# A change to a kernel

A Trainium2 kernel in raw Bass. Each change is traced through the code before it is run; then its result is given, and at the end why.

## The inputs

From the reference program:

~~~python
kernel_name = 'mk_perceiver_d2_seqx_r4_d91a01'
~~~

The reference program's inputs, by name, type and shape:

~~~text
x: float32 [2, 64, 256]
ctx_2048: float32 [2, 1024, 512]
L0_xattn_Wq: float32 [256, 1024]
L0_xattn_Wkv: float32 [512, 2048]
L0_xattn_null_kv: float32 [2, 64]
L0_xattn_Wout: float32 [1024, 256]
L0_xattn_ln_scale: float32 [256]
L0_xattn_ln_bias: float32 [256]
L0_attn_Wq: float32 [256, 256]
L0_attn_Wk: float32 [256, 256]
L0_attn_Wv: float32 [256, 256]
L0_attn_Wo: float32 [256, 256]
L0_attn_bo: float32 [256]
L0_attn_ln_g: float32 [256]
L0_attn_ln_b: float32 [256]
L0_attn_q_gamma: float32 [64]
L0_attn_k_gamma: float32 [64]
L0_ffn_gate_w1: float32 [256, 256]
L0_ffn_gate_b1: float32 [256]
L0_ffn_gate_w2: float32 [8, 256]
L0_ffn_gate_b2: float32 [8]
L0_ffn_W1: float32 [1024, 256]
L0_ffn_b1: float32 [1024]
L0_ffn_W2: float32 [256, 1024]
L0_ffn_b2: float32 [256]
L0_ffn_TW1: float32 [8, 1024, 256]
L0_ffn_Tb1: float32 [8, 1024]
L0_ffn_TW2: float32 [8, 256, 1024]
L0_ffn_Tb2: float32 [8, 256]
L1_xattn_w_qkv: float32 [768, 256]
L1_xattn_w_proj: float32 [256, 256]
L1_xattn_b_proj: float32 [256]
L1_attn_norm_w: float32 [256]
L1_attn_in_w: float32 [1288, 256]
L1_attn_conv_w: float32 [768, 4]
L1_attn_conv_b: float32 [768]
L1_attn_dt_bias: float32 [8]
L1_attn_A_log: float32 [8]
L1_attn_D_param: float32 [8]
L1_attn_gnorm_w: float32 [512]
L1_attn_out_w: float32 [256, 512]
L1_attn_scorer_w1: float32 [64, 256]
L1_attn_scorer_w2: float32 [1, 64]
L1_attn_summ_w: float32 [64, 256]
L1_attn_q_w: float32 [64, 256]
L1_attn_k_w: float32 [64, 64]
L1_attn_v_w: float32 [256, 64]
L1_attn_gate_w: float32 [256, 512]
L1_ffn_W1: float32 [8, 256, 1024]
L1_ffn_b1: float32 [8, 1024]
L1_ffn_W2: float32 [8, 1024, 256]
L1_ffn_b2: float32 [8, 256]
L1_ffn_Wr: float32 [256, 8]
L1_ffn_br: float32 [8]
~~~

## The kernel

This version passes the check below. Parts that the changes do not touch are left out, as marked.

~~~python
from contextlib import ExitStack
import concourse.bass as bass
import numpy as np
from concourse import mybir
ALU = mybir.AluOpType
ACT = mybir.ActivationFunctionType
F32 = mybir.dt.float32
F32R = mybir.dt.float32r
AX_X = mybir.AxisListType.X
P = 128
B, NQ, DIM = 2, 64, 256
TOK = B * NQ
NCTX, CTX = 1024, 512
KT = DIM // P
# ... lines 15 to 18 left out
PAIRS = H0 // 2
HA = 4
F, E = 1024, 8
FT = F // P
H1, DH1 = 16, 16
DIN, DST, NH, HD = 512, 128, 8, 64
CONV, TAPS = DIN + 2 * DST, 4
CHT = CONV // P
XST = DIN // P
# ... lines 28 to 34 stand in the diff
UNIT = 2048
TERMS = ((0, 0), (0, 1), (1, 0))
UNITS = (["wq", "wk0", "wk1", "wv0", "wv1", "wout", "att", "f1b"] + [f"f1e{e}" for e in range(E)]
         + ["f2b"] + [f"f2e{e}" for e in range(E)] + ["xat", "mb1", "mb2", "mb3"]
         + [f"m1e{e}" for e in range(E)] + [f"m2e{e}" for e in range(E)])
SPLIT = [u for u in UNITS if u[:3] in ("f1e", "f2b", "f2e", "m1e", "m2e")]
RELEASE = {u: n + 1 for n, u in enumerate([u for u in UNITS if u not in SPLIT])}
HALF, SLOTS = UNIT // 2, 4
# ... lines 43 to 87 left out
NCONST = _lay(CONST, [("ident", P), ("neghalf", 1), ("ones", P), ("same", P), ("causal", P), ("tie", P), ("neg", P),
                      ("hmask", 8), ("dec", E), ("fold", NQ), ("headof", 2), ("sum4", 2 * 32),
                      ("ownhead", 32)])
NCOLS = _lay(COLS, [("gate_b1", KT), ("conv_w", CHT * TAPS), ("conv_b", CHT), ("nk", 1), ("gw2", KT * E),
                    ("wr", KT * E), ("D", DIN // P), ("gnorm_w", DIN // P)])
NVECS = _lay(VECS, [("ln_scale", DIM), ("ln_bias", DIM), ("ln_g", DIM), ("ln_b", DIM), ("bo", DIM),
                    ("qk_gamma", 2 * DH0), ("gate_b2", E), ("nv", DH0), ("b_proj", DIM), ("norm_w", DIM),
                    ("dt_bias", NH), ("A_log", NH), ("sw2", SD), ("br", E)])
BIAS1, BIAS2 = (0, F), (F, F + DIM)
BIAS_AT = (0, 32, 64)
NROWS = F + DIM
# ... lines 99 to 109 left out
def plan_places():
    last, plan = {}, []
    def put(unit, place, after=None):
        need = []
        before = last.get(place)
        if before in SPLIT:
# ... lines 116 to 128 left out
    for n, unit in enumerate(units[:freed]):
        place = cycle[n % len(cycle)]
        put(unit, place, after="wout" if n < len(cycle) else None)
    for n in range(NC):
        put(units[freed + n], NR + NA + NB + n, after="xat")
    for n, unit in enumerate(units[freed + NC:]):
# ... lines 135 to 137 left out
PLACE = {unit: place for unit, place, _ in PLAN}
LANDED = {unit: 16 * sum(1 for _, q, _ in PLAN[:n + 1] if q == place) for n, (unit, place, _) in enumerate(PLAN)}
def bc(ap, axis, n):
    shape = list(ap.shape)
    shape.insert(axis, n)
    return ap.unsqueeze(axis).to_broadcast(shape)
def cut(base, at, *free):
    n = 1
    for f in free:
        n *= f
    ap = base[:, at:at + n]
    if len(free) == 1:
        return ap
    axes = "abcd"[:len(free)]
    return ap.rearrange(f"p ({' '.join(axes)}) -> p {' '.join(axes)}", **dict(zip(axes, free)))
ONCE = {
# ... lines 154 to 169 stand in the diff
        def sb(name, *free):
            return stack.enter_context(nc.sbuf_tensor(name, [P, *free], F32))
        names = {}
        def ev(name):
            if name not in names:
                names[name] = stack.enter_context(nc.semaphore(name))
            return names[name]
        ticked = {kind: [] for kind in ONCE}
        def made(name):
            kind = next(k for k, results in ONCE.items() if name in results)
            return ev(kind), ONCE[kind].index(name) + 1
        def tick(name):
            kind = next(k for k, results in ONCE.items() if name in results)
            ticked[kind].append(name)
            assert ticked[kind] == ONCE[kind][:len(ticked[kind])], "ONCE is not in the program's order"
            return ev(kind), 1
# ... lines 186 to 203 left out
        pbuf = sb("pbuf", 4 * 1152)
        work = sb("work", PAIRS * TOK)
# ... lines 206 to 208 left out
        BR = stack.enter_context(nc.sbuf_tensor("bias_rows", [P, NROWS + P], F32R))
# ... lines 210 to 212 left out
        xT = sb("xT", KT, TOK)
        vsb = sb("vsb", DIM)
        small = sb("small", 320)
        def c_(name):
            return const[:, CONST[name][0]:CONST[name][1]]
# ... lines 218 to 229 left out
        ident = c_("ident")
        cw = p_("conv_w").rearrange("p (t k) -> p t k", t=CHT)
        W = [stack.enter_context(nc.psum_tensor(f"W{n}", [P, 1024], F32)) for n in range(4)]
        def bank(n):
            return W[n // 2][:, 512 * (n % 2):512 * (n % 2) + 512]
        st6, mv = cut(small, 0, 6), cut(small, 6, 2)
        ve, rstd = cut(small, 8, 1), cut(small, 9, 1)
        ve2, rstd2 = cut(small, 300, 2), cut(small, 302, 2)
        mx = cut(small, 10, 2)
        zs = cut(small, 12, 2)
        stat = cut(small, 16, ROWT, 2)
        null_s = cut(small, 48, B * PAIRS)
        negm = cut(small, 64, B * PAIRS)
        rinv0, w_null = cut(small, 80, ROWT), cut(small, 96, ROWT)
        ssq, rqk = cut(small, 112, 8), cut(small, 120, 8)
        smax, ssum, srec = cut(small, 128, 4), cut(small, 132, 4), cut(small, 136, 4)
        hmean = cut(small, 140, KT, B)
        gmix = cut(small, 144, B, E)
        selfmax = cut(small, 176, B * PAIRS)
        z1 = cut(small, 192, B * PAIRS, 2)
        z1s, rinv1 = cut(small, 224, B * PAIRS), cut(small, 240, B * PAIRS)
# ... lines 251 to 257 stand in the diff
        hmask = cut(small, 310, 2)
        top = scr[:, UNIT:]
        op = [cut(top, 1024 * n, CT, 4, NQ) for n in range(2)]
        oT0 = cut(top, 2048, PAIRS, TOK)
        probs0 = cut(pbuf, 0, 2, NCTX)
        stage = [cut(top, 3072, CHUNK), cut(pbuf, 2048, CHUNK)] \
            + [cut(fixed, PLACE["wv0"] * UNIT + n * CHUNK, CHUNK) for n in range(2)] \
            + [cut(pbuf, 3072, CHUNK), cut(work, 0, CHUNK)]
        QF = cut(work, 0, PAIRS, TOK)
        NVL = cut(vsb, 0, 2, DH0)
        DW = [cut(hn, P * n, 2, NQ) for n in range(2)]
        gatew = cut(pbuf, 4096, KT, DIM)
# ... lines 270 to 276 left out
        U = cut(work, 0, F)
        HG, HM = cut(pbuf, 0, KT, TOK), cut(pbuf, 256, KT, B * E)
        G3T = BR[:, NROWS:]
        rows_raw = cut(pbuf, 2048, NROWS)
        G3, M3 = cut(pbuf, 1024, 96), cut(pbuf, 1024, 64)
        gtok, mask = G3[:, 0:E + 1], M3[:, 0:E]
        def w_slot(part, p):
            n = p % SLOTS
            return WH[:, n, :] if part == 0 else (WL01[:, n, :] if n < 2 else WL23[:, n - 2, :])
# ... lines 286 to 292 left out
        ROWSUM = [cut(work, 512 * i, 4, B, NQ) for i in range(KT)]
        RB, OT1 = cut(xn, 0, KT, TOK), cut(hn, 0, KT, TOK)
        probs1 = cut(pbuf, 0, 4, 1152)
        XP, C1 = cut(scr, 0, CHT - XST, B, PAD), cut(scr, 832, XST, TOK)
        XC, TH = cut(scr, 1600, CHT, TOK), cut(scr, 2368, CHT, TOK)
        ZS, ZT = cut(scr, 3136, DIN), cut(scr, 3648, DIN)
        DTX = cut(scr, 4672, DIN)
        EX, MT = cut(pbuf, 0, NH, TOK), cut(pbuf, 1024, NH, TOK)
        YA, YSQ = cut(pbuf, 2048, XST, TOK), cut(scr, 3648, XST, TOK)
# ... lines 302 to 310 stand in the diff
            uses67 += [("op_sb", CT * g + c) for c in range(CT)] + [("oT_sb", g)]
        def bank67(kind, n):
            return bank(6 + uses67.index((kind, n)) % 2)
        def q_keys(j, b):
            return W[QK_SET[j]][:, :].rearrange("p (h c b q) -> p c h b q", h=2, c=CT, b=B)[:, :, :, b, :]
        def q_raw(j):
            at = PLACE["wq" if j < PAIRS // 2 else "wk0"] * UNIT + (j % (PAIRS // 2)) * CT * P
            return cut(fixed, at, CT, 2, NQ)
        def q_split(part, j):
            return QP[part][:, :, j, :].rearrange("p c (h q) -> p c h q", h=2)
        def chunk_of(n, part):
            k = n % 4
            return CXT[part][:, k, :] if n % 8 < 4 else CXN[part][:, 2 * k:2 * k + 2, :]
# ... lines 324 to 336 left out
        def _(sync):
            sync.dma_start(x[:, :], x_in).then_inc(ev("x_in"), 16)
            first = CONST["ones"][0]
# ... lines 340 to 347 left out
            def load_keys(half, done):
                part = slice(half * HALF, (half + 1) * HALF)
                sync.dma_start(unit("wk0")[:, part], units_in[UNITS.index("wk0")][:, part]).then_inc(ev(done), 16)
# ... lines 351 to 359 left out
            for n in range(3, len(PLAN)):
# ... lines 361 to 369 left out
                if PLAN[n][0] == "xat":
                    sync.wait_ge(ev("y_ps"), 1)
                    for at in BIAS_AT[0:2]:
                        for raw, (lo, hi) in ((work, BIAS1), (xn, BIAS2)):
# ... lines 374 to 379 left out
        def _(pool):
# ... lines 381 to 387 left out
            def keep_w(part, p):
                if part == 0:
# ... lines 390 to 399 left out
            for n in range(N_RSQRT):
# ... lines 401 to 403 left out
                pool.tensor_tensor(dst, src, c_("neghalf").to_broadcast([P, wide]), ALU.pow)\
# ... lines 405 to 425 left out
                if n == 8:
                    pool.memset(M3, 0.0).then_inc(ev("m3_zero"), 1)
# ... lines 428 to 430 left out
                if n == 6:
# ... lines 432 to 438 left out
                    for n, (raw, (lo, hi)) in enumerate(((work, BIAS1), (xn, BIAS2))):
                        for m, at in enumerate(BIAS_AT[0:2]):
# ... lines 441 to 455 left out
        def _(act):
            turned = [0]
            def keep_xT(ps):
                turned[0] += 1
                act.wait_ge(ev("xT_ps"), turned[0])
                act.copy(xT[:, :, :], ps[:, 0:DIM].rearrange("p (k t) -> p k t", k=KT)).then_inc(ev("xT_sb"), 1)
            def keep_w_hi(u, halves=(0, 1)):
                for p in [half_of(u, n) for n in halves]:
                    act.wait_ge(ev(f"place{PLACE[u]}"), LANDED[u])
                    act.wait_ge(ev(slot_free(p)[0]), slot_free(p)[1])
                    act.copy(w_slot(0, p), half_in(p)).then_inc(ev(hi_done(p)[0]), 1)
# ... lines 467 to 479 left out
            def keep_hi(n):
# ... lines 481 to 485 left out
                act.copy(chunk_of(n, 0), stage_of(n)).then_inc(ev("ctx_hi"), 1)
# ... lines 487 to 490 left out
            def keep_q(j):
                act.wait_ge(ev("qp_ps"), j + 1)
                act.copy(q_raw(j), q_keys(j, 1)).then_inc(ev("q_raw"), 1)
                act.copy(q_split(0, j), q_keys(j, 0)).then_inc(ev("qh_sb"), 1)
            def keep_first_q():
                act.wait_ge(ev("qp_ps"), 1)
                act.copy(q_split(0, 0), q_keys(0, 0)).then_inc(ev("qh_sb"), 1)
# ... lines 498 to 500 left out
                act.copy(q_raw(0), q_keys(0, 1)).then_inc(ev("q_raw"), 1)
            def keep_q_hi(j):
                act.wait_ge(ev("sim_done"), j + 1)
                act.wait_ge(ev("q_raw"), j + 1)
                act.copy(q_split(0, j), q_raw(j)).then_inc(ev("qh_sb"), 1)
# ... lines 506 to 519 left out
            def softmax0(r):
# ... lines 521 to 523 left out
                act.activation(probs0[:, r % 2, :], W[r % 2][:, :], ACT.Exp, bias=negm[:, r:r + 1],
                               accum_out=stat[:, r, 1:2]).then_inc(ev("exp_done"), 1)
# ... lines 526 to 550 left out
            keep_xT(bank(1))
# ... lines 552 to 554 left out
            act.copy(QR, bank(3)[:, 0:DIM]).then_inc(*tick("qr_sb"))
            act.activation(SQ[:, 1], bank(3)[:, 0:DIM], ACT.Square).then_inc(*tick("sqq_ready"))
            act.wait_ge(*made("vA_ps"))
            act.copy(vsb[:, :], bank(6)[:, 0:DIM])
            act.copy(VSW, bank(7)[:, 0:DIM]).then_inc(ev("v_sb"), 1)
            act.wait_ge(*made("qTA_ps"))
            act.copy(QKT[:, 0:2], bank(4)[:, 0:DIM].rearrange("p (t m) -> p t m", t=2)).then_inc(*tick("qTA_sb"))
            act.wait_ge(*made("kTA_ps"))
            act.copy(QKT[:, 2:4], bank(5)[:, 0:DIM].rearrange("p (t m) -> p t m", t=2)).then_inc(*tick("kTA_sb"))
            act.wait_ge(*made("simA_max"))
            act.activation(SA, SA, ACT.Exp, scale=DH0 ** -0.5).then_inc(*tick("simA_exp"))
            keep_w_hi("f1e0", [0])
            act.wait_ge(*made("ptA_ps"))
            act.copy(PTA, bank(5)[:, 0:DIM].rearrange("p (t m) -> p t m", t=2)).then_inc(*tick("ptA_sb"))
            keep_xT(bank(0))
            keep_w_hi("f1e0", [1])
            keep_xT(bank(0))
# ... lines 572 to 574 left out
            for o in range(KT):
                act.activation(HG[:, o, :], bank(1)[:, o * P:(o + 1) * P], ACT.Relu, bias=p_("gate_b1")[:, o:o + 1])\
# ... lines 577 to 579 left out
            for e in range(E):
                for b in range(B):
                    act.mul(XS[0][:, e, :, b * NQ:(b + 1) * NQ], xT[:, :, b * NQ:(b + 1) * NQ], gmix[:, b, e:e + 1])\
# ... lines 583 to 585 left out
                if e == 2:
                    act.wait_ge(ev("gT_ps"), 1)
                    act.copy(G3T[0:96, :], bank(3)[0:96, 0:TOK]).then_inc(*tick("gT_sb"))
# ... lines 589 to 594 left out
            for k in range(KT):
                w = unit("xat")[:, k * 768:k * 768 + 512].rearrange("p (j d) -> p j d", d=32)
                ins = act.copy(WDUP[:, k].rearrange("p n m (j u d) -> p (n m j) u d", j=2, u=2), bc(w, 2, 2))
            ins.then_inc(*tick("xat_dup"))
            act.activation(z1[:, 0, 0:1], c_("neghalf"), ACT.Exp)
            keep_xT(bank(4))
            act.wait_ge(*made("k1_ps"))
            act.copy(K1, bank(7).rearrange("p (m t) -> p m t", m=4)).then_inc(*tick("k1_sb"))
            def keep_own(b, jp):
# ... lines 604 to 607 left out
                act.copy(SELF[:, b].rearrange("p (m j) q -> p m j q", j=2)[:, :, jp, :],
# ... lines 609 to 613 left out
            for r in range(ROWT + 2):
                if r >= 2:
                    q = r - 2
                    for n, (t, bk) in enumerate(((0, 4), (6, 7))):
# ... lines 618 to 620 left out
                        act.copy(PT1[q % 2][:, t:t + 3, :], bank(bk)[:, 0:3 * P].rearrange("p (t m) -> p t m", t=3))\
                            .then_inc(ev("pt1_sbA"), 1)
                if r < ROWT:
# ... lines 624 to 628 left out
                    act.activation(probs1[:, r % 4, 0:NCTX], W[r % 2][:, :], ACT.Exp, bias=negm[:, m:m + 1],
                                   accum_out=z1[:, m, 0:1])
                    if r == 1:
                        act.wait_ge(ev("self_sb"), 4)
                    act.activation(probs1[:, r % 4, NCTX + NQ * b:NCTX + NQ * (b + 1)], SELF[:, b, j, :], ACT.Exp,
                                   bias=negm[:, m:m + 1], accum_out=z1[:, m, 1:2]).then_inc(ev("exp1_done"), 1)
                    if r == 0:
                        act.wait_ge(*made("v1_ps"))
                        act.copy(vsb[:, :], bank(4)[:, 0:DIM]).then_inc(ev("v_sb"), 1)
                        keep_own(1, 0)
            for i in range(KT):
                act.wait_ge(*made(f"rb{i}_ps"))
                act.copy(RB[:, i, :], bank(RB_BANK[i])[:, 0:TOK]).then_inc(*tick(f"rb{i}_sb"))
            act.activation(expA, v_("A_log"), ACT.Exp).then_inc(*tick("expA"))
            for i in range(CHT - XST):
                for k in range(TAPS):
                    act.mul(DIAG[:, i, k, :], ident, cw[:, XST + i, k:k + 1])
                act.mul(DIAG[:, i, TAPS, :], ident, p_("conv_b")[:, XST + i:XST + i + 1])
            for t in range(XST):
                ins = act.mul(DIAG_D[:, t, :], ident, p_("D")[:, t:t + 1])
            ins.then_inc(*tick("diag_ready"))
            keep_xT(bank(0))
            act.wait_ge(*made("dtn_ready"))
            act.activation(dte, dtn, ACT.Exp).then_inc(*tick("dte"))
            act.wait_ge(*made("dte"))
            act.activation(dte, dte, ACT.Ln, bias=1.0).then_inc(*tick("dtl"))
            for t in (2, 3):
                act.wait_ge(ev("raw_ps"), t + 2)
                act.activation(C1[:, t, :], bank(RAW_BANK[t])[:, 0:TOK], ACT.Identity, bias=p_("conv_b")[:, t:t + 1],
                               scale=cw[:, t, TAPS - 1:TAPS]).then_inc(ev("tap3"), 1)
            act.activation(spare, c_("neghalf"), ACT.Exp)
            act.wait_ge(*made("cums_ps"))
            act.copy(cums, bank(4)[:, 0:NH]).then_inc(*tick("cums"))
            act.wait_ge(*made("cums"))
            def decays(hf):
                act.wait_ge(*made(f"decay{hf}_ps"))
                for h in range(4 * hf, 4 * hf + 4):
                    ex = act.activation(EX[:, h, :], W[1][:, h * TOK:(h + 1) * TOK], ACT.Exp, bias=cums[:, h:h + 1])
                ex.then_inc(*tick(f"ex{hf}_ready"))
            def conv_tanh(pair):
                act.wait_ge(ev("conv_done"), pair + 1)
                act.activation(TH[:, 2 * pair:2 * pair + 2, :], C1[:, 2 * pair:2 * pair + 2, :], ACT.Tanh, scale=0.5)\
# ... lines 671 to 674 left out
            act.wait_ge(*made("conv45_ps"))
            act.activation(TH[:, XST:, :], bank(5)[:, 0:2 * TOK].rearrange("p (t m) -> p t m", t=2), ACT.Tanh, scale=0.5)\
                .then_inc(*tick("th45"))
            conv_tanh(1)
            act.wait_ge(*made("z_ps"))
            act.activation(ZT, bank(4), ACT.Tanh, scale=0.5).then_inc(*tick("z_tanh"))
            for hf in range(2):
                act.wait_ge(*made(f"ya{hf}_ready"))
# ... lines 683 to 715 stand in the diff
            hidden(1, ACT.Gelu, "m2e1")
            keep_w_hi("m2e1", [1])
            for e in range(2, E):
                keep_w_hi(f"m2e{e}")
        @block.vector
        def _(dve):
            steps, asked, given = [0], [0], [0]
            def step(ins):
                steps[0] += 1
                ins.then_inc(ev("vector_step"), 1)
                dve.wait_ge(ev("vector_step"), steps[0])
# ... lines 727 to 784 left out
            def softmax0(r):
                dve.wait_ge(ev("sim_done"), r + 1)
                step(dve.tensor_reduce(mx[:, r % 2:r % 2 + 1], W[r % 2][:, :], AX_X, ALU.max))
# ... lines 788 to 802 left out
            def null_probs(g):
# ... lines 804 to 808 left out
                dve.tensor_tensor(DW[g % 2], bc(c_("fold"), 1, 2), bc(w_null[:, 2 * g:2 * g + 2], 2, NQ), ALU.mult)\
# ... lines 810 to 814 left out
            for r in range(ROWT + 1):
# ... lines 816 to 822 left out
                if r == 2:
                    dve.wait_ge(ev("vecs_in"), 16)
                    dve.tensor_tensor(NVL, bc(v_("nv"), 1, 2), bc(c_("headof"), 2, DH0), ALU.mult).then_inc(*tick("nv_ready"))
# ... lines 826 to 855 left out
            step(dve.tensor_reduce(ssq[:, 0:HA], SQ[:, 0].rearrange("p (h d) -> p h d", h=HA), AX_X, ALU.add))
# ... lines 857 to 862 left out
            step(dve.tensor_reduce(ssq[:, HA:], SQ[:, 1].rearrange("p (h d) -> p h d", h=HA), AX_X, ALU.add))
            rsqrt(dve.tensor_scalar(ssq[:, HA:], ssq[:, HA:], 1.0 / DH0, 1e-16, ALU.mult, ALU.max))
            dve.wait_ge(*made("simA_ps"))
            for m in range(2):
                ins = dve.tensor_reduce(smax[:, 2 * m:2 * m + 2], bank(m)[:, 0:2 * NQ].rearrange("p (i q) -> p i q", i=2),
                                        AX_X, ALU.max)
# ... lines 869 to 906 left out
                    step(dve.tensor_copy(gtok[:, E:E + 1], c_("ones")[:, 0:1]))
# ... lines 908 to 943 left out
            def spread_sums(i):
                inverse = rinv1.rearrange(of_half, b=B, i=KT)[:, i]
                dve.tensor_tensor(ROWSUM[i], bc(inverse, 3, NQ), bc(bc(c_("fold"), 1, B), 1, 4), ALU.mult)\
# ... lines 947 to 952 left out
            for r in range(ROWT + 4):
# ... lines 954 to 964 left out
                if r < ROWT:
                    m = (r % 2) * PAIRS + r // 2
                    dve.wait_ge(ev("sim1_done"), r + 1)
                    step(dve.tensor_reduce(mx[:, r % 2:r % 2 + 1], W[r % 2][:, :], AX_X, ALU.max))
                    if r < B:
# ... lines 970 to 972 left out
                        dve.tensor_reduce(top_of[:, :, 0], own[0], AX_X, ALU.max).then_inc(ev("own_max"), 1)
                        dve.wait_ge(ev("self_sb"), (1, 3)[r])
                        step(dve.tensor_reduce(top_of[:, :, 1], own[1], AX_X, ALU.max))
# ... lines 976 to 1040 left out
            dve.wait_ge(*made("dtl"))
# ... lines 1042 to 1057 left out
            dve.wait_ge(*made("th45"))
# ... lines 1059 to 1062 left out
            def heads_of(pair):
# ... lines 1064 to 1069 left out
                dve.wait_ge(*made("G_ps"))
# ... lines 1071 to 1074 left out
            dve.wait_ge(*made("z_tanh"))
# ... lines 1076 to 1082 left out
            dve.wait_ge(*made("ssq_ps"))
            rsqrt(dve.tensor_scalar(ve, bank(1)[:, 0:1], 1.0 / DIN, 1e-5, ALU.mult, ALU.add))
            dve.wait_ge(*made("y_tok_ps"))
            give(dve.tensor_scalar(xn[:, :], bank(2)[:, 0:DIM], rstd, None, ALU.mult))
            dve.wait_ge(ev("xn_ready"), given[0])
            step(dve.tensor_tensor(x[:, :], x[:, :], xn[:, :], ALU.add))
            dve.wait_ge(*made("sc_ps"))
# ... lines 1090 to 1126 stand in the diff
            dve.wait_ge(*made("hn_hi"))
            dve.tensor_tensor(HNS[1], hn[:, :], f32(HNS[0]), ALU.subtract).then_inc(*tick("hn_lo"))
            dve.wait_ge(*made("route_ps"))
            step(dve.tensor_tensor(rl, bank(1)[:, 0:E], v_("br"), ALU.add))
            step(dve.tensor_reduce(rmax, rl, AX_X, ALU.max))
            step(dve.scalar_tensor_tensor(out=req, in0=rl, scalar=rmax, in1=c_("dec"), op0=ALU.is_equal, op1=ALU.mult))
            step(dve.tensor_reduce(rsel, req, AX_X, ALU.max))
            dve.wait_ge(ev("m3_zero"), 1)
            dve.tensor_scalar(M3.rearrange("p (n e) -> p n e", n=2)[:, :, 0:E], bc(req, 1, 2), rsel, None, ALU.is_equal)\
                .then_inc(*tick("mask_ready"))
            dve.wait_ge(*made("mask_ready"))
            for hf in range(2):
                dve.tensor_tensor(DM.rearrange("p (e t) -> p e t", e=E)[:, 4 * hf:4 * hf + 4], bc(ident, 1, 4),
                                  bc(mask[:, 4 * hf:4 * hf + 4], 2, TOK), ALU.mult).then_inc(ev("dm_ready"), 1)
            dve.tensor_scalar(rneg, rmax, -1.0, None, ALU.mult).then_inc(*tick("rneg"))
            for n, (hf, k) in enumerate(QUARTERS):
                dve.wait_ge(ev("xm_ps"), XM_AT[1][n] + 1)
                dve.tensor_copy(XS[1][:, 4 * hf:4 * hf + 4, k, :],
                                bank(XM_BANK[XM_AT[1][n]]).rearrange("p (e t) -> p e t", e=4)).then_inc(ev("xl_sb"), 1)
            dve.wait_ge(*made("rz"))
            step(dve.reciprocal(gate, rz))
# ... lines 1148 to 1166 left out
        def _(pe):
# ... lines 1168 to 1170 left out
            def stay_warm(n, times):
                for _ in range(times):
                    pe.matmul(bank(n)[:, 0:P], ident, ident, start=True, stop=True)
# ... lines 1174 to 1177 left out
            def turn_x(dst, src, let_go=False):
                taken[0] += 1
                pe.wait_ge(ev("xn_ready"), taken[0])
                mm = pe.transpose(dst[:, 0:P], src[:, 0:P], ident)
                if let_go:
                    mm.then_inc(ev("units_used"), 1)
                kept_turned(pe.transpose(dst[:, P:2 * P], src[:, P:2 * P], ident))
            pe.wait_ge(ev("warm_in"), 1)
            for _ in range(8):
# ... lines 1187 to 1189 left out
            stay_warm(0, 3)
            wq = unit("wq").rearrange("p (k n) -> p k n", k=KT)
            need("wq")
            for j in range(PAIRS):
                for k in range(KT):
                    mm = pe.matmul(W[3][:, j * P:(j + 1) * P], wq[:, k, j * P:(j + 1) * P], xT[:, k, :],
# ... lines 1196 to 1220 left out
            def sim(r):
# ... lines 1222 to 1227 left out
                for c in range(CT):
                    if j == 0:
                        pe.wait_ge(ev("ctx_lo"), 8 * b + c + 1)
                    for n, (a, z) in enumerate(TERMS):
# ... lines 1232 to 1236 left out
            def turn_probs(r):
                pe.wait_ge(ev("probs_ready"), r + 1)
                for c in range(2):
# ... lines 1240 to 1244 left out
                    for t in range(4):
                        mm = pe.transpose(bank(4 + c)[:, t * P:(t + 1) * P],
                                          probs0[:, r % 2, (4 * c + t) * P:(4 * c + t + 1) * P], ident)
# ... lines 1248 to 1254 left out
            def attend(g):
# ... lines 1256 to 1261 left out
                for c in range(CT):
                    ps = free67("op_sb", CT * g + c)[:, 0:2 * P]
                    for t in range(KEYT):
                        for n, (a, z) in enumerate(TERMS):
# ... lines 1266 to 1448 left out
            for e in range(E):
# ... lines 1450 to 1458 left out
                if e == 0:
                    pe.wait_ge(ev("gtok_ready"), 1)
                    pe.transpose(bank(3)[0:96, 0:P], G3, ident).then_inc(ev("gT_ps"), 1)
# ... lines 1462 to 1537 left out
            def turn1(r):
                pe.wait_ge(ev("exp1_done"), r + 1)
                for c in range(3):
# ... lines 1541 to 1546 left out
                    for t in range(3):
                        mm = pe.transpose(bank((4, 5, 7)[c])[:, t * P:(t + 1) * P],
                                          probs1[:, r % 4, (3 * c + t) * P:(3 * c + t + 1) * P], ident)
# ... lines 1550 to 1563 left out
            sum4 = c_("sum4").rearrange("p (h m) -> p h m", h=2)
            def spread_rows(i):
                pe.wait_ge(*made(f"sums{i}_ready"))
                for jj in range(4):
                    mm = pe.matmul(bank(RB_BANK[i])[32 * jj:32 * jj + 32, 0:TOK], c_("ownhead"),
# ... lines 1569 to 1589 left out
            for n, k in enumerate((1, 0)):
# ... lines 1591 to 1593 left out
            for n in range(2):
                pe.matmul(bank(2 + n), ident, bc(c_("neg"), 1, 4), start=True, stop=False, skip_group_check=True)
            stay_warm(6, 5)
# ... lines 1597 to 1605 left out
            for k in range(KT):
                mm = pe.matmul(bank(4)[:, 0:NH], xT[:, k, :], wd[:, k, :], start=(k == 0), stop=(k == KT - 1))
            mm.then_inc(*tick("dt_ps"))
            def raw(t, dst):
                for k in range(KT):
                    mm = pe.matmul(dst, wx[:, k, t * P:(t + 1) * P], xT[:, k, :], start=(k == 0), stop=(k == KT - 1))
# ... lines 1612 to 1617 left out
            pe.matmul(bank(4)[:, 0:NH], c_("causal"), dtAn, start=True, stop=True).then_inc(*tick("cums_ps"))
            for h in range(NH):
                mm = pe.matmul(W[1][:, h * TOK:(h + 1) * TOK], dtA[:, h:h + 1].to_broadcast([P, P]), c_("causal"), start=False,
# ... lines 1621 to 1627 left out
            for i in range(CHT - XST):
                dst = bank(5)[:, i * P:(i + 1) * P]
                pe.matmul(dst, DIAG[:, i, TAPS, :], c_("ones"), start=True, stop=False)
                for k in range(TAPS):
                    mm = pe.matmul(dst, DIAG[:, i, k, :], XP[:, i, :, k:k + NQ], start=False, stop=(k == TAPS - 1))
            mm.then_inc(*tick("conv45_ps"))
            def turn_xs(pair):
                pe.wait_ge(*made(f"xc{pair}"))
                for n in range(2):
                    mm = pe.transpose(bank(XS_BANK[pair])[:, n * P:(n + 1) * P], XC[:, 2 * pair + n, :], ident)
                mm.then_inc(*tick(f"xs{pair}_ps"))
            def gates(tiles):
                for t in tiles:
                    for k in range(KT):
                        mm = pe.matmul(bank(4)[:, t * P:(t + 1) * P], wz[:, k, t * P:(t + 1) * P], xT[:, k, :],
# ... lines 1643 to 1645 left out
            pe.wait_ge(*made("cums"))
            gates((0, 1))
            pe.wait_ge(*made("xc45"))
            pe.matmul(bank(5)[:, 2 * P:3 * P], XC[:, 4, :], XC[:, 5, :], start=True, stop=True).then_inc(*tick("G_ps"))
            turn_xs(1)
            gates((2, 3)).then_inc(*tick("z_ps"))
# ... lines 1652 to 1664 left out
            def squares(tiles):
                for t in tiles:
                    mm = pe.matmul(bank(1)[:, 0:1], YSQ[:, t, :], c_("ones")[:, 0:1], start=(t == 0), stop=(t == XST - 1))
                return mm
            stay_warm(3, 2)
# ... lines 1670 to 1672 left out
            pe.wait_ge(*made("ysq0_ready"))
# ... lines 1674 to 1676 left out
            pe.wait_ge(*made("ysq1_ready"))
            squares((2, 3)).then_inc(*tick("ssq_ps"))
            mixed(3).then_inc(*tick("y_tok_ps"))
            stay_warm(3, 5)
# ... lines 1681 to 1684 left out
            kw = w3[0:SD, 384:448]
            vw = w3[0:SD, 448:704]
            gw2 = w3[:, 704:1728].rearrange("p (k n) -> p k n", k=4)
            for k in range(KT):
                mm = pe.matmul(bank(1)[:, 0:SD], xT[:, k, :], sw1[:, k, :], start=(k == 0), stop=(k == KT - 1))
            mm.then_inc(*tick("sc_ps"))
            for n, w in enumerate((summ, qw)):
                for k in range(KT):
# ... lines 1693 to 1724 stand in the diff
            for k in range(KT):
                mm = pe.matmul(bank(1)[:, 0:E], xT[:, k, :], wr[:, k, :], start=(k == 0), stop=(k == KT - 1))
# ... lines 1727 to 1742 stand in the diff
                    pe.wait_ge(ev("xl_sb"), 2 * (e // 4 + 1))
                if e == E - 1:
                    pe.wait_ge(ev("rows2_split"), 2)
                if e < E - 1:
                    layer1(f"m1e{e}", e)
                else:
                    last_of_layer1(f"m1e{e}", 1, G3T[0:64, :])
            pe.matmul(bank(0)[:, 0:DIM], G3T[0:64, :], BR[0:64, F:NROWS], start=True, stop=True)\
# ... lines 1751 to 1764 left out
def _lay_units(i):
# ... lines 1766 to 1768 left out
    u = {"wq": [(i["L0_xattn_Wq"], P)], "wk0": [(wk[:512], P)], "wk1": [(wk[512:], P)],
# ... lines 1770 to 1775 left out
         "mb3": [(i["L1_attn_scorer_w1"].T, P), (i["L1_attn_summ_w"].T, P), (i["L1_attn_q_w"].T, P),
                 (i["L1_attn_k_w"].T, SD), (i["L1_attn_v_w"].T, SD), (i["L1_attn_gate_w"].T, P)]}
# ... lines 1778 to 1783 left out
def _lay_constants():
    t = np.arange(P)
    same = (t[:, None] // NQ == t[None, :] // NQ)
    causal = same & (t[:, None] <= t[None, :])
    c = {"ident": np.eye(P), "ones": np.ones((P, P)), "same": same, "causal": causal,
         "tie": same & (t[:, None] < t[None, :]), "neg": np.where(causal, 0.0, -1e30),
# ... lines 1790 to 1795 left out
def kernel(**inputs):
# ... lines 1797 to 1800 left out
    c = {"gate_b1": _columns(i["L0_ffn_gate_b1"]), "conv_w": _columns(i["L1_attn_conv_w"]),
         "conv_b": _columns(i["L1_attn_conv_b"]), "nk": np.concatenate([nk, nk]),
         "gw2": _columns(i["L0_ffn_gate_w2"].T), "wr": _columns(i["L1_ffn_Wr"]),
# ... lines 1804 to 1832 left out
~~~

## The check

Each version is built for the chip and then run in the instruction-level simulator with its race detector on. The run must end, and the outputs must be finite and agree with the reference within bounds. A version can fail by a data race, a semaphore race, a deadlock, NaN or inf, wrong values, a read of memory that it has not written, or a refusal by the build. The simulator fills memory that was never written with NaN and refuses most reads of bytes that still belong to an earlier tile. The race detector takes semaphore waits and drains, with what follows from them, as order. Queue order serves between TensorE's matmuls and transposes, except in the row-tile case below; on another engine it does not order a compute instruction's write after an earlier compute instruction's read, whatever the distance. It also counts as data races, when nothing orders them, two engines on one PSUM bank and 32-partition quadrant, reads included; two matmuls from different row tiles of one tiling mode into one bank and quadrant; and two Pool instructions in which different Q7 cores both read or both write the same 16 partitions, the cores being counted from each operand's start partition. A wait on an engine's compute instruction covers its earlier compute instructions. Most reads of SBUF or PSUM bytes last written under another tensor's name are refused, padding included.

## Change 1, to the kernel above

~~~diff
--- before.py
+++ after.py
@@ -28,7 +28,7 @@
 PAD = NQ + TAPS - 1
 POOL, SD, RETDIM = 50, 64, 16
 QUARTERS = [(hf, k) for hf in range(2) for k in range(KT)]
-XM = [(part, hf, k) for hf in range(2) for part in range(2) for k in range(KT)]
+XM = [(part, hf, k) for hf in range(2) for k in range(KT) for part in (1, 0)]
 XM_BANK = (1, 7, 2, 3, 6, 0, 1, 7)
 XM_AT = [[XM.index((part, hf, k)) for hf, k in QUARTERS] for part in range(2)]
 GIVEN_MOE = 7
@@ -154,16 +154,16 @@
     "tensor_made": [
         "null_ps", "out0_ps", "kA_ps", "qA_ps", "vA_ps", "qTA_ps", "kTA_ps", "simA_ps", "ptA_ps", "outA_ps", "gh_ps", "g_ps",
         "q1_ps", "k1_ps", "v1_ps", "rb0_ps", "rb1_ps", "o1T1_ps", "o1T0_ps", "out1_ps", "dt_ps", "cums_ps", "decay0_ps", "decay1_ps",
-        "conv45_ps", "xs0_ps", "G_ps", "xs1_ps", "z_ps", "ym0_ps", "ym1_ps", "ssq_ps", "y_tok_ps", "sc_ps", "pq_ps", "km_ps", "vm_ps", "lg_ps",
-        "scT_ps", "rank_ps", "pmT_ps", "retT_ps", "ret_ps", "gate_ps", "route_ps", "maskT_ps"],
+        "conv45_ps", "xs0_ps", "G_ps", "xs1_ps", "z_ps", "ym0_ps", "ym1_ps", "ssq_ps", "y_tok_ps", "sc_ps", "pq_ps", "scT_ps", "km_ps", "vmT_ps",
+        "rank_ps", "lg_ps", "vm_ps", "vg_ps", "pmT_ps", "gate_ps", "ret_ps", "route_ps", "maskT_ps"],
     "scalar_made": [
         "sqk_ready", "qr_sb", "sqq_ready", "qTA_sb", "kTA_sb", "simA_exp", "ptA_sb", "gT_sb", "xat_dup", "k1_sb", "rb0_sb", "rb1_sb", "expA", "diag_ready", "dte",
-        "dtl", "cums", "ex0_ready", "ex1_ready", "th45", "z_tanh", "ysq0_ready", "ysq1_ready", "pq_sb", "sct", "km_sb",
-        "vm_sb", "pm_exp", "pmT_sb", "retT_sb", "gate_tanh", "hn_hi", "rz", "maskT_sb"],
+        "dtl", "cums", "ex0_ready", "ex1_ready", "th45", "z_tanh", "ysq0_ready", "ysq1_ready", "sct", "pq_sb", "km_sb", "vmT_sb",
+        "vm_sb", "pm_exp", "vg_sb", "pmT_sb", "gate_tanh", "hn_hi", "maskT_sb", "rz"],
     "vector_made": [
         "null_sb", "nv_ready", "kn_ready", "simA_max", "probsA", "hm_ready", "gT_lo", "sums0_ready", "sums1_ready", "o1_ready1", "o1_ready0",
         "dtn_ready", "xp_sb", "dtA_ready", "xc0", "xc45", "xc1", "M0_ready", "M1_ready", "ya0_ready", "ya1_ready", "scz", "scb_ready",
-        "cmp_ready", "lmax", "pm_ready", "hn_lo", "mask_ready", "rneg"],
+        "cmp_ready", "tie_ready", "lmax", "pm_ready", "hn_lo", "mask_ready", "rneg"],
 }
 def perceiver_kernel(nc, x_in, ctx_in, ctxT_in, units_in, const_in, cols_in, vecs_in, rows_in, gate_in, out):
     with ExitStack() as stack:
@@ -251,7 +251,7 @@
         dta, dtm, dtn, dte = (cut(small, 256 + 8 * n, NH) for n in range(4))
         dt, expA, dtA, dtAn = (cut(small, 128 + 8 * n, NH) for n in range(4))
         dneg, cums = cut(small, 160, NH), cut(small, 168, NH)
-        scz, sct, score, msum, mtrue, cnt, rm = (cut(small, 288 + n, 1) for n in range(7))
+        scz, _, _, msum, mtrue, cnt, rm = (cut(small, 288 + n, 1) for n in range(7))
         lmax, zsum, zrec = (cut(small, 297 + n, 1) for n in range(3))
         rl, req = (cut(small, 176 + 8 * n, E) for n in range(2))
         rmax, rsel, rneg, rz, gate = (cut(small, 304 + n, 1) for n in range(5))
@@ -302,9 +302,9 @@
         DIAG_D, DIAG = cut(pbuf, 2560, XST, P), cut(pbuf, 3072, CHT - XST, TAPS + 1, P)
         spare = cut(small, 312, 1)
         PQ, KM, VM = cut(pbuf, 3072, 2, TOK), cut(pbuf, 3328, TOK), cut(pbuf, 3456, DIM)
-        SCB, SCT, CMP, CMP2, KEEP, KEEPS = (cut(pbuf, 3712 + P * n, P) for n in range(6))
+        SCB, SCT, CMP, CMP2, ABOVE, KEEPS = (cut(pbuf, 3712 + P * n, P) for n in range(6))
+        VMT, VG, OWN = cut(pbuf, 0, KT, TOK), cut(pbuf, 256, DIM), cut(pbuf, 512, P)
         LG, PEN, PM, PMT = (cut(work, P * n, P) for n in range(4))
-        RET, RETT = cut(work, 512, DIM), cut(work, 768, KT, TOK)
         GTH, G1 = cut(scr, 832, DIM), cut(scr, 1088, DIM)
         uses67 = []
         for g in range(GROUPS):
@@ -683,33 +683,40 @@
                 act.activation(YSQ[:, 2 * hf:2 * hf + 2, :], YA[:, 2 * hf:2 * hf + 2, :], ACT.Square)\
                     .then_inc(*tick(f"ysq{hf}_ready"))
             keep_xT(bank(0))
+            act.wait_ge(*made("scz"))
+            act.activation(SCT, scz.to_broadcast([P, P]), ACT.Tanh, scale=0.5).then_inc(*tick("sct"))
             act.wait_ge(*made("pq_ps"))
             act.copy(PQ[0:SD], bank(2)[0:SD, 0:2 * TOK].rearrange("p (n t) -> p n t", n=2)).then_inc(*tick("pq_sb"))
-            act.wait_ge(*made("scz"))
-            act.activation(sct, scz, ACT.Tanh, scale=0.5).then_inc(*tick("sct"))
             act.wait_ge(*made("km_ps"))
             act.copy(KM[0:SD, :], bank(3)[0:SD, 0:TOK]).then_inc(*tick("km_sb"))
+            act.wait_ge(*made("vmT_ps"))
+            act.copy(VMT, bank(4)[:, 0:DIM].rearrange("p (k t) -> p k t", k=KT)).then_inc(*tick("vmT_sb"))
             act.wait_ge(*made("vm_ps"))
-            act.copy(VM, bank(4)[:, 0:DIM]).then_inc(*tick("vm_sb"))
+            act.copy(VM, bank(0)[:, 0:DIM]).then_inc(*tick("vm_sb"))
             act.wait_ge(*made("lmax"))
             act.activation(PM, LG, ACT.Exp, bias=lmax, accum_out=zsum).then_inc(*tick("pm_exp"))
+            act.wait_ge(*made("vg_ps"))
+            act.copy(VG, bank(4)[:, DIM:2 * DIM]).then_inc(*tick("vg_sb"))
             act.wait_ge(*made("pmT_ps"))
-            act.copy(PMT, bank(0)[:, 0:P]).then_inc(*tick("pmT_sb"))
-            act.wait_ge(*made("retT_ps"))
-            act.copy(RETT, bank(3)[:, 0:DIM].rearrange("p (k t) -> p k t", k=KT)).then_inc(*tick("retT_sb"))
+            act.copy(PMT, bank(3)[:, 0:P]).then_inc(*tick("pmT_sb"))
             act.wait_ge(*made("gate_ps"))
             act.activation(GTH, bank(6)[:, 0:DIM], ACT.Tanh, scale=0.5).then_inc(*tick("gate_tanh"))
-            keep_xT(bank(0))
             act.wait_ge(ev("xn_ready"), GIVEN_MOE)
             act.copy(HNS[0], hn[:, :]).then_inc(*tick("hn_hi"))
-            act.wait_ge(*made("rneg"))
-            act.activation(rl, rl, ACT.Exp, bias=rneg, accum_out=rz).then_inc(*tick("rz"))
-            act.wait_ge(*made("maskT_ps"))
-            act.copy(G3T[0:64, :], bank(0)[0:64, 0:TOK]).then_inc(*tick("maskT_sb"))
-            for n, (hf, k) in enumerate(QUARTERS):
+            keep_xT(bank(0))
+            def keep_masked_hi(n):
+                hf, k = QUARTERS[n]
                 act.wait_ge(ev("xm_ps"), XM_AT[0][n] + 1)
                 act.copy(XS[0][:, 4 * hf:4 * hf + 4, k, :], bank(XM_BANK[XM_AT[0][n]]).rearrange("p (e t) -> p e t", e=4))\
                     .then_inc(ev("xh_sb"), 1)
+            for n in range(2):
+                keep_masked_hi(n)
+            act.wait_ge(*made("maskT_ps"))
+            act.copy(G3T[0:64, :], bank(5)[0:64, 0:TOK]).then_inc(*tick("maskT_sb"))
+            for n in range(2, 4):
+                keep_masked_hi(n)
+            act.wait_ge(*made("rneg"))
+            act.activation(rl, rl, ACT.Exp, bias=rneg, accum_out=rz).then_inc(*tick("rz"))
             for e in range(2, E):
                 keep_w_hi(f"m1e{e}")
             keep_w_hi("m2e0")
@@ -1090,37 +1097,34 @@
             dve.scalar_tensor_tensor(out=SCB[:, 0:SD], in0=bank(1)[:, 0:SD], scalar=0.0, in1=v_("sw2"), op0=ALU.max,
                                      op1=ALU.mult, accum_out=scz).then_inc(*tick("scz"))
             dve.wait_ge(*made("sct"))
-            step(dve.tensor_scalar(score, sct, 0.5, 0.5, ALU.mult, ALU.add))
-            dve.tensor_scalar(SCB, c_("ones"), score, None, ALU.mult).then_inc(*tick("scb_ready"))
+            dve.tensor_scalar(SCB, SCT, 0.5, 0.5, ALU.mult, ALU.add).then_inc(*tick("scb_ready"))
+            dve.wait_ge(*made("scb_ready"))
             dve.wait_ge(*made("scT_ps"))
-            step(dve.tensor_copy(SCT, bank(7)[:, 0:P]))
-            dve.scalar_tensor_tensor(out=CMP, in0=SCT, scalar=score, in1=c_("same"), op0=ALU.is_lt, op1=ALU.mult)
-            step(dve.scalar_tensor_tensor(out=CMP2, in0=SCT, scalar=score, in1=c_("tie"), op0=ALU.is_equal,
-                                          op1=ALU.mult))
-            dve.tensor_tensor(CMP, CMP, CMP2, ALU.add).then_inc(*tick("cmp_ready"))
-            step(dve.tensor_tensor_reduce(out=KEEP, in0=SCT, in1=c_("same"), scale=1.0, scalar=0.0, op0=ALU.mult,
-                                          op1=ALU.add, accum_out=msum))
+            score, others = SCB[:, 0:1], bank(7)[:, 0:P]
+            dve.scalar_tensor_tensor(out=CMP, in0=others, scalar=score, in1=c_("same"), op0=ALU.is_lt, op1=ALU.mult)\
+                .then_inc(*tick("cmp_ready"))
+            dve.scalar_tensor_tensor(out=CMP2, in0=others, scalar=score, in1=c_("tie"), op0=ALU.is_equal,
+                                     op1=ALU.mult).then_inc(*tick("tie_ready"))
+            step(dve.scalar_tensor_tensor(out=ABOVE, in0=others, scalar=0.5, in1=c_("same"), op0=ALU.is_gt, op1=ALU.mult))
+            dve.wait_ge(*made("rank_ps"))
+            step(dve.scalar_tensor_tensor(out=KEEPS, in0=bank(1)[:, 0:P], scalar=float(POOL), in1=ABOVE,
+                                          op0=ALU.is_lt, op1=ALU.mult, accum_out=cnt))
+            step(dve.tensor_scalar(PEN, KEEPS, -1.0, 1e9, ALU.add, ALU.mult))
+            dve.wait_ge(*made("lg_ps"))
+            step(dve.scalar_tensor_tensor(out=LG, in0=bank(5)[:, 0:P], scalar=RETDIM ** -0.5, in1=PEN, op0=ALU.mult,
+                                          op1=ALU.add))
+            dve.tensor_reduce(lmax, LG, AX_X, ALU.max, negate=True).then_inc(*tick("lmax"))
+            step(dve.scalar_tensor_tensor(out=OWN, in0=others, scalar=1.0, in1=c_("same"), op0=ALU.mult, op1=ALU.mult,
+                                          accum_out=msum))
             step(dve.tensor_scalar(mtrue, msum, 1.0 / NQ, 0.3, ALU.mult, ALU.is_gt))
-            dve.wait_ge(*made("rank_ps"))
-            step(dve.scalar_tensor_tensor(out=KEEP, in0=bank(1)[:, 0:P], scalar=float(POOL), in1=c_("same"),
-                                          op0=ALU.is_lt, op1=ALU.mult))
-            step(dve.scalar_tensor_tensor(out=KEEPS, in0=SCT, scalar=0.5, in1=KEEP, op0=ALU.is_gt, op1=ALU.mult,
-                                          accum_out=cnt))
-            dve.tensor_scalar(PEN, KEEPS, -1.0, 1e9, ALU.add, ALU.mult)
-            dve.wait_ge(*made("lg_ps"))
-            step(dve.scalar_tensor_tensor(out=LG, in0=bank(5)[:, 0:P], scalar=RETDIM ** -0.5, in1=KEEPS, op0=ALU.mult,
-                                          op1=ALU.mult))
-            step(dve.tensor_tensor(LG, LG, PEN, ALU.add))
-            dve.tensor_reduce(lmax, LG, AX_X, ALU.max, negate=True).then_inc(*tick("lmax"))
-            step(dve.scalar_tensor_tensor(out=rm, in0=cnt, scalar=0.0, in1=mtrue, op0=ALU.is_gt, op1=ALU.mult))
-            step(dve.tensor_scalar(rm, rm, 0.5, None, ALU.mult))
             dve.wait_ge(*made("pm_exp"))
             step(dve.reciprocal(zrec, zsum))
             dve.tensor_scalar(PM, PM, zrec, None, ALU.mult).then_inc(*tick("pm_ready"))
+            step(dve.scalar_tensor_tensor(out=rm, in0=cnt, scalar=0.0, in1=mtrue, op0=ALU.is_gt, op1=ALU.mult))
+            step(dve.tensor_scalar(rm, rm, 0.5, None, ALU.mult))
             dve.wait_ge(*made("ret_ps"))
-            step(dve.tensor_copy(RET, bank(2)[:, 0:DIM]))
             dve.wait_ge(*made("gate_tanh"))
-            step(dve.scalar_tensor_tensor(out=G1, in0=GTH, scalar=1.0, in1=RET, op0=ALU.add, op1=ALU.mult))
+            step(dve.scalar_tensor_tensor(out=G1, in0=GTH, scalar=1.0, in1=bank(2)[:, 0:DIM], op0=ALU.add, op1=ALU.mult))
             step(dve.scalar_tensor_tensor(out=x[:, :], in0=G1, scalar=rm, in1=x[:, :], op0=ALU.mult, op1=ALU.add))
             give(norm(x[:, :], hn[:, :], 1e-5))
             assert given[0] == GIVEN_MOE
@@ -1693,32 +1697,33 @@
                     mm = pe.matmul(bank(2)[0:SD, n * P:(n + 1) * P], w[:, k, :], xT[:, k, :],
                                    start=(k == 0), stop=(k == KT - 1))
             mm.then_inc(*tick("pq_ps"))
-            for k in range(KT):
-                pe.matmul(bank(6)[:, 0:DIM], xT[:, k, :], gw2[:, k, :], start=(k == 0), stop=False)
+            pe.matmul(bank(6)[:, 0:DIM], xT[:, 0, :], gw2[:, 0, :], start=True, stop=False)
+            pe.wait_ge(*made("scb_ready"))
+            pe.transpose(bank(7)[:, 0:P], SCB, ident).then_inc(*tick("scT_ps"))
             pe.wait_ge(*made("pq_sb"))
             pe.matmul(bank(3)[0:SD, 0:P], kw, PQ[0:SD, 0, :], start=True, stop=True).then_inc(*tick("km_ps"))
-            pe.matmul(bank(4)[:, 0:DIM], PQ[0:SD, 0, :], vw, start=True, stop=True).then_inc(*tick("vm_ps"))
+            for k in range(KT):
+                mm = pe.matmul(bank(4)[:, k * P:(k + 1) * P], vw[:, k * P:(k + 1) * P], PQ[0:SD, 0, :], start=True, stop=True)
+            mm.then_inc(*tick("vmT_ps"))
+            pe.wait_ge(*made("cmp_ready"))
+            pe.matmul(bank(1)[:, 0:P], c_("ones"), CMP, start=True, stop=False)
+            pe.wait_ge(*made("tie_ready"))
+            pe.matmul(bank(1)[:, 0:P], c_("ones"), CMP2, start=False, stop=True).then_inc(*tick("rank_ps"))
             pe.wait_ge(*made("km_sb"))
             pe.matmul(bank(5)[:, 0:P], PQ[0:SD, 1, :], KM[0:SD, :], start=True, stop=True).then_inc(*tick("lg_ps"))
-            stay_warm(7, 2)
-            pe.wait_ge(*made("scb_ready"))
-            pe.transpose(bank(7)[:, 0:P], SCB, ident).then_inc(*tick("scT_ps"))
-            stay_warm(0, 5)
-            pe.wait_ge(*made("cmp_ready"))
-            pe.matmul(bank(1)[:, 0:P], c_("ones"), CMP, start=True, stop=True).then_inc(*tick("rank_ps"))
-            stay_warm(3, 10)
+            pe.matmul(bank(0)[:, 0:DIM], PQ[0:SD, 0, :], vw, start=True, stop=True).then_inc(*tick("vm_ps"))
+            pe.wait_ge(*made("vmT_sb"))
+            for k in range(KT):
+                mm = pe.matmul(bank(4)[:, DIM:2 * DIM], VMT[:, k, :], gw2[:, 2 + k, :], start=(k == 0), stop=(k == KT - 1))
+            mm.then_inc(*tick("vg_ps"))
+            pe.matmul(bank(6)[:, 0:DIM], xT[:, 1, :], gw2[:, 1, :], start=False, stop=False)
             pe.wait_ge(*made("pm_ready"))
-            pe.transpose(bank(0)[:, 0:P], PM, ident).then_inc(*tick("pmT_ps"))
+            pe.transpose(bank(3)[:, 0:P], PM, ident).then_inc(*tick("pmT_ps"))
             pe.wait_ge(*made("pmT_sb"))
+            pe.wait_ge(*made("vg_sb"))
+            pe.matmul(bank(6)[:, 0:DIM], PMT, VG, start=False, stop=True).then_inc(*tick("gate_ps"))
             pe.wait_ge(*made("vm_sb"))
-            for k in range(KT):
-                mm = pe.matmul(bank(3)[:, k * P:(k + 1) * P], VM[:, k * P:(k + 1) * P], PMT, start=True, stop=True)
-            mm.then_inc(*tick("retT_ps"))
             pe.matmul(bank(2)[:, 0:DIM], PMT, VM, start=True, stop=True).then_inc(*tick("ret_ps"))
-            pe.wait_ge(*made("retT_sb"))
-            for k in range(KT):
-                mm = pe.matmul(bank(6)[:, 0:DIM], RETT[:, k, :], gw2[:, 2 + k, :], start=False, stop=(k == 1))
-            mm.then_inc(*tick("gate_ps"))
             stay_warm(5, 14)
             turn_x(bank(0), hn, let_go=True)
             wr = p_("wr").rearrange("p (k e) -> p k e", k=KT)
@@ -1727,16 +1732,15 @@
             mm.then_inc(*tick("route_ps"))
             stay_warm(4, 5)
             pe.wait_ge(*made("mask_ready"))
-            pe.transpose(bank(0)[0:64, 0:P], M3, ident).then_inc(*tick("maskT_ps"))
+            pe.transpose(bank(5)[0:64, 0:P], M3, ident).then_inc(*tick("maskT_ps"))
             pe.wait_ge(*made("hn_lo"))
             for n, (part, hf, k) in enumerate(XM):
                 pe.wait_ge(ev("dm_ready"), hf + 1)
-                if XM_BANK[n] == 0:
-                    pe.wait_ge(*made("maskT_sb"))
                 if n >= 6:
-                    pe.wait_ge(ev("xh_sb"), n - 5)
+                    pe.wait_ge(ev(("xl_sb", "xh_sb")[n % 2]), 1)
                 pe.matmul(bank(XM_BANK[n]), HNS[part][:, k * P:(k + 1) * P], DM[:, hf * 512:(hf + 1) * 512],
                           start=True, stop=True).then_inc(ev("xm_ps"), 1)
+            pe.wait_ge(*made("maskT_sb"))
             for e in range(E):
                 if e % 4 == 0:
                     pe.wait_ge(ev("xh_sb"), 2 * (e // 4 + 1))
~~~

### Trace

1. The hunks, in order.
- `XM` becomes part-inner with (1, 0); `XM_BANK` is unchanged, and `XM_AT` follows from `XM`.
- `ONCE` is reordered. Added: `vmT_ps`, `vg_ps`, `vmT_sb`, `vg_sb`, `tie_ready`. Gone: the `retT` and `retT_sb` names.
- `small`: the `sct` and `score` columns are dropped. `pbuf`: `KEEP` becomes `ABOVE`; `VMT` 0..256, `VG` 256..512 and `OWN` 512..640 are new. `work`: `RET` and `RETT` go.
- ScalarE: `SCT` is written through a broadcast `scz`; `VMT` from bank 4, `VM` from bank 0, `VG` from bank 4, `PMT` from bank 3; `hn_hi` precedes `keep_xT`; the mask comes from bank 5; `rz` is last.
- VectorE: a new score, rank, logits and mean chain that reads banks 7, 1, 5 and 2 directly.
- TensorE: a new order with banks 0 to 7; the gate uses `VG`; the rank is two accumulated matmuls.
- TensorE tail: `maskT` goes to bank 5, and the `xh_sb`/`xl_sb` waits are rewritten.

2. `XM` by hand: n=0 (1,0,0), 1 (0,0,0), 2 (1,0,1), 3 (0,0,1), 4 (1,1,0), 5 (0,1,0), 6 (1,1,1), 7 (0,1,1). The banks are 1,7,2,3,6,0,1,7. `XM_AT[0]` = 1,3,5,7 and `XM_AT[1]` = 0,2,4,6. Do the reuses wait for the right reader? n=6 reuses bank 1, whose n=0 product VectorE copies with its first `xl_sb`; `ev(("xl_sb", "xh_sb")[n % 2])` gives `xl_sb` >= 1. n=7 reuses bank 7, whose n=1 product ScalarE copies first; the wait is `xh_sb` >= 1. Both match. The copies wait on `xm_ps` 2,4,6,8 and 1,3,5,7, each the exact product.

3. Tick order against `ONCE`. TensorE ticks sc, pq, scT, km, vmT, rank, lg, vm, vg, pmT, gate, ret, route, maskT; the list is identical. ScalarE ticks sct, pq, km, vmT, vm, pm_exp, vg, pmT, gate_tanh, hn_hi, maskT, rz; identical. VectorE ticks scz, scb, cmp, tie, lmax, pm, hn_lo, mask, rneg; identical. The assertion in `tick` holds on the printed ticks.

4. Can the three queues lock? TensorE stops first at `scb_ready`; that needs `sct`, which needs `scz`, which needs only `sc_ps`. ScalarE then waits `pq_ps`, which is issued before the `scb_ready` wait. VectorE waits `scT_ps`, issued right after `scb_ready`. TensorE's `cmp_ready` and `tie_ready` depend only on bank 7. `rank_ps` and `lg_ps` need `km_sb`, which comes after `km_ps`. ScalarE waits `vm_ps` before `lmax`; TensorE issues `vm_ps` with only earlier waits satisfied. `pm_ready` needs `pm_exp`, which needs `lmax`. `vg_ps` needs `vmT_sb`, which precedes `lmax` on ScalarE. `pmT_ps`, `pmT_sb`, `vg_sb`, `gate_ps` and `ret_ps` then follow in one direction. No cycle.

5. Tail locks: ScalarE waits `xm_ps` 2 and 4 before `maskT_ps`, while TensorE issues the mask transpose before the whole `XM` loop and waits for `maskT_sb` only after it. n=6 needs VectorE's first copy, which follows `rneg` on its queue; n=7 needs `xh_sb` 1, which follows n=1. VectorE's wait for `rz` comes after its four copies, and ScalarE's `rz` needs only `rneg` by then. The chain ends.

6. The new bytes in `pbuf`. `EX` holds 0..1024 earlier, written by ScalarE and used in the decay stage. Is `VMT` (ScalarE) or `OWN` (VectorE) a write over an unfinished read? ScalarE has waited `scz`, which VectorE increments after the waits on `ssq_ps` and `y_tok_ps`, so the head products are past. VectorE's own earlier reads are covered by the `step` waits since. `VG` follows the same `scz` wait. Lines 270 to 276 and 286 to 292, where some other views are laid, are left out; nothing printed places live data in 0..640 here. `ABOVE` takes the old `KEEP` bytes, 4224..4352, inside old `DIAG`; VectorE waited `th45`, which follows `conv45_ps`.

7. `SCB` is written twice by VectorE: first in columns 0..64 with `scz`, then whole after `sct`. `sct` follows ScalarE's wait on `scz`, so the second write is ordered. `score = SCB[:, 0:1]` is a pointer scalar, which the Trainium skill's Vector engine page says can be read stale without a semaphore; `dve.wait_ge(*made("scb_ready"))` stands before it. `SCT` has one writer, ScalarE, and its reader waits `sct`. `scz.to_broadcast([P, P])` is a zero step in the free dimension of an SBUF read, with partitions in dim 0.

8. PSUM bank by bank, for conflicts.
- Bank 7: the transpose is written after `scb_ready`; only VectorE reads it; the next write is `XM` n=1, behind `dm_ready`.
- Bank 1: rank is written after `cmp_ready`, past VectorE's `sc` read. `route` and n=0 come after `rank_ps` was read.
- Bank 4: `vmT` in 0..256 is read before `vmT_sb`; `vg` in 256..512 waits `vmT_sb`. `stay_warm(4, 5)` comes after `vg_sb`.
- Bank 0: `vm` comes after `scb_ready`, hence after `keep_xT(bank(0))`; `turn_x` follows the wait on `vm_sb`.
- Bank 3: `pmT` comes after `km_sb`; n=3 is far behind `pmT_sb`.
- Bank 2: `ret` comes after `pq_sb`; VectorE reads it before `give`, and n=2 follows.
- Bank 5: `lg` is read before `lmax`, hence before `pm_ready`; `stay_warm(5, 14)` is later. The mask transpose follows it, and ScalarE's read ends before `pe.wait_ge(*made("maskT_sb"))`, ahead of layer 1.
- Bank 6: ScalarE's read is before `gate_tanh`, which VectorE waits on before `xn_ready`.
Each closes on a named wait.

9. Row tiles: `km`, `vmT`, `vm` and `lg` contract over 64 rows, the others over 128. Does a 64-row write meet a 128-row one in the same bank unordered? Bank 4 has `vmT_sb` between, bank 3 `km_sb`, bank 5 `pm_ready`, bank 0 `vm_sb`. The two `vmT` matmuls share rows 0..63.

10. Accumulation. Bank 6 opens with one `start=True`, adds `xT[:, 1]`, then `PMT` with `VG` and `stop=True`; no other start touches bank 6 between. Bank 1 opens with `CMP` and adds `CMP2`; bank 1 sees nothing else between. Bank 4's `vg` start clears the bits of the whole bank, but the PSUM page of the Trainium skill says bits only, and 0..256 is already read.

11. Values. `VMT[:, k]` = `vw` columns transposed times `PQ` = VM transposed. `VG` = VM times the upper half of `gw2`; PM times `VG` equals the old (PM VM) times that half. Shapes: 128x128 by 128x256. Rank: the column sums of `CMP` plus `CMP2` equal the sum of the old single matrix. `KEEPS` = (rank < 50) times (score > 0.5) times same, as before. `LG` = scaled logits plus `PEN`. For dropped columns the old value was -1e9 and the new is about -1e9 plus a small logit; beside a kept column both exponentiate to 0. If no column is kept, `cnt` is 0 and `rm` is 0, with finite terms. `OWN` sums score times same for `msum`, the old sum.

12. Operand rules. `G1` has one PSUM input, bank 2, with `GTH` in SBUF; `KEEPS`, `LG`, `CMP`, `CMP2`, `ABOVE` and `OWN` have one each. All start at partition 0. `CMP`, `CMP2` and `ABOVE` are independent; the `step` on `ABOVE` covers it before `KEEPS`. `rm` waits on stepped `cnt` and `mtrue`. `lmax` is followed by a step, and ScalarE waits its tick.

13. `hn_hi` now precedes `keep_xT`. It reads `hn` after `xn_ready` = 7, and the transposes only read `hn`. By then `ret_ps` and `gate_ps` are past, so TensorE has no old reader pending apart from warm-up. `XS[0]` is written after `xm_ps` 2, which also covers the mask transpose. `rl` is overwritten only after `rneg`, behind VectorE's reads of it.

14. Weighing: no fault found. The riskiest new accesses are `VMT`/`VG`/`OWN` over old `EX`, closed by `act.wait_ge(*made("scz"))` and VectorE's steps, and the reuse of banks 1 and 7, closed by the alternating wait. What remains is the views left out. The forecast is a pass.

Verdict before the run: it passes the check (chance of passing: 87 in 100).

### Result

The version passed the check. It also gave the right result on a Trainium2 chip.

## Why change 1 passed

A near version failed with a data race:

~~~text
PsumBankConflict: PSUM bank conflict (core 0): PE WRITE(W3) and the earlier DVE READ(W3) both use PSUM bank 7, partitions 0-31, and nothing orders them: the earlier instruction is DVE instruction #386 and engine PE is only synchronized with DVE instructions through #385.
[cut]
~~~

From that version to this one:

~~~diff
--- before.py
+++ after.py
@@ -1718,5 +1718,4 @@
             mm.then_inc(*tick("vg_ps"))
             pe.matmul(bank(6)[:, 0:DIM], xT[:, 1, :], gw2[:, 1, :], start=False, stop=False)
-            stay_warm(7, 1)
             pe.wait_ge(*made("pm_ready"))
             pe.transpose(bank(3)[:, 0:P], PM, ident).then_inc(*tick("pmT_ps"))
~~~

The tightest place is bank 7. The change drops the SBUF copy of the transposed scores, and `others = bank(7)[:, 0:P]` is now read by VectorE for `CMP`, `CMP2`, `ABOVE` and, after `lmax`, for `OWN`. TensorE's last wait on VectorE before `pe.wait_ge(*made("pm_ready"))` is `tie_ready`, which covers reads only through `CMP2`.

The near version had `stay_warm(7, 1)` in front of the `pm_ready` wait. Its warm-up matmul writes bank 7 while nothing orders it after the later reads. The message gives TensorE as synchronized through #385 and the reader as #386. These are likely `CMP2` and `ABOVE`; the message does not name them. `OWN` was likewise uncovered there; the printed part of the message does not report that pair.

Without that line, TensorE's next write to bank 7 is the `XM` product at n=1. It stands behind `pm_ready`, ticked after `OWN` on the same queue, and behind `mask_ready`, `hn_lo` and `dm_ready`. A wait on an engine's compute instruction covers its earlier compute instructions, so every read of `others` is ordered before it.

The deciding rule is the check's: two engines on one bank and quadrant need order, reads included. The PSUM page of the Trainium skill says such an overlap raises `PSUM_COLLISION` on trn2.

The trace in hindsight. The forecast was right. Step 8 decided it: bank 7's "next write is `XM` n=1, behind `dm_ready`", which comes after all four reads of `others`. It did not note that `pm_ready` already covers `OWN`, and step 14 ranked other accesses as riskier.

Step 4 is false in "depend only on bank 7": `CMP` and `CMP2` also take `score` from `SCB`, behind `dve.wait_ge(*made("scb_ready"))`. It is also false in "`rank_ps` and `lg_ps` need `km_sb`": both rank matmuls stand before `pe.wait_ge(*made("km_sb"))`, so only `lg_ps` needs it. The absence of a cycle still holds. Step 1 is false in "the `retT`" name: the removed tick is `retT_ps`.

Step 6 rested in part on left-out views. The pass settles that doubt for the simulator, and the correct result on a chip is reported separately.

To carry over. When a change replaces an SBUF copy of a PSUM result by direct reads, list every later read of that bank and check that each TensorE write to it, warm-up matmuls included, waits on a tick at or after the last read.
